# A change to a kernel

A Trainium2 kernel in raw Bass. Each change is traced through the code before it is run; then its result is given, and at the end why.

## The inputs

From the reference program:

~~~python
kernel_name = 'mk_adaln_d2_jaxref_r8_750dd2'
~~~

The reference program's inputs, by name, type and shape:

~~~text
L0_attn_x: float32 [16, 256, 128]
L0_attn_A: float32 [16]
L0_attn_W_b: float32 [16, 128]
L0_attn_b_b: float32 [16]
L0_attn_W_c: float32 [128, 16]
L0_attn_b_c: float32 [128]
L0_attn_D: float32 [128]
L0_attn_W_t: float32 [1, 128]
L0_attn_b_t: float32 [1]
L0_attn_W_o: float32 [128, 128]
L0_attn_b_o: float32 [128]
L0_ffn_gate_weight: float32 [8, 128]
L0_ffn_gate_up_proj: float32 [8, 256, 128]
L0_ffn_down_proj: float32 [8, 128, 128]
L0_ffn_similarity_matrix: float32 [8, 8]
L0_c: float32 [16, 128]
L0_wmod: float32 [128, 768]
L1_attn_w_q: float32 [128, 128]
L1_attn_w_k: float32 [128, 128]
L1_attn_w_v: float32 [128, 128]
L1_attn_w_o: float32 [128, 128]
L1_attn_rel_emb: float32 [65, 8]
L1_ffn_Wr1: float32 [128, 32]
L1_ffn_br1: float32 [32]
L1_ffn_Wr2: float32 [32, 8]
L1_ffn_br2: float32 [8]
L1_ffn_Ws1: float32 [128, 512]
L1_ffn_bs1: float32 [512]
L1_ffn_Ws2: float32 [512, 128]
L1_ffn_bs2: float32 [128]
L1_ffn_We1: float32 [8, 128, 512]
L1_ffn_be1: float32 [8, 512]
L1_ffn_We2: float32 [8, 512, 128]
L1_ffn_be2: float32 [8, 128]
L1_c: float32 [16, 128]
L1_wmod: float32 [128, 768]
~~~

## The kernel

This version passes the check below. Parts that the changes do not touch are left out, as marked.

~~~python
from contextlib import ExitStack
import concourse.bass as bass
from concourse import mybir
F32 = mybir.dt.float32
BF16 = mybir.dt.bfloat16
U32 = mybir.dt.uint32
ALU = mybir.AluOpType
ACT = mybir.ActivationFunctionType
AX = mybir.AxisListType.X
P = 128
B, S, D = 16, 256, 128
TOK = B * S
NT = TOK // P
CH = 512
NC = TOK // CH
TPC = CH // P
N = 16
H, HD = 16, 8
REL = 32
EPS = 1e-5
NEG = -1e18
E = 8
# ... lines 23 to 25 left out
THRESHOLD = 0.7
RANK_AT = 2
NP = B // 2
HS = 2 * H
QH = H // 4
PH = HS // 4
BLK = S // REL
BX = 2 * REL - 1
BQ = 2 * REL
BG = 8
PQ = S + P
PX = PQ + REL
RING = 5
HALF = 12
VW = HD + 1
LOWEST = -3e38
W1W = I1 + I1 + KB1 + D
OB = I1 + I1 + KB1
GT = 256
UT = 4
NG = (2 * TOK + E * (GT - 1)) // GT
FULL = (NG - 1) // UT
LAST = NG - FULL * UT
RW = D + 1
KT = TOK // GT
GROUPS = 4
GC = NC // GROUPS
GN = GC * TPC
GE = GN * E
AREA = E * TOK
SPARE = NG - 2 * TOK // GT
PADR = (E + SPARE) * GT
def build(nc, A, out):
    ctx = ExitStack()
    with ctx:
        def sb(name, shape, dt=F32):
            return ctx.enter_context(nc.sbuf_tensor("sb_" + name, shape, dt))
        def sem(name):
            return ctx.enter_context(nc.semaphore(name))
        bank = [ctx.enter_context(nc.psum_tensor(f"bank{i}", [P, 512], F32)) for i in range(8)]
        def scratch(name, shape, dt=F32):
            return nc.dram_tensor(name, shape, dt).ap()
        X = sb("X", [P, NT, D])
        GATE = sb("GATE", [P, 2, B, D])
# ... lines 70 to 74 left out
        MOD = sb("MOD", [P, 2, 6, B])
        GG = sb("GG", [B, 4, D])
        GT1 = sb("GT1", [B, 4, D])
        ST = sb("ST", [P, NT, 6])
        MV = sb("MV", [P, NT, 2])
        RSTD = sb("RSTD", [P, NT])
        SD = sb("SD", [P, NT])
        XN = sb("XN", [P, 2, TPC, D])
        epsc = sb("epsc", [P, 1])
        TMP = sb("TMP", [P, 2, CH])
        ARENA = 154 * 1024 // 4
        arena = sb("arena", [P, ARENA])
        class Region:
            def __init__(self, at=0):
                self.at = at
            def take(self, n, dt=F32):
                words = n if dt == F32 else (n + 1) // 2
                v = arena[:, self.at:self.at + words]
                self.at += words
                assert self.at <= ARENA, self.at * 4
                return v if dt == F32 else v.bitcast(BF16)
        R = Region()
        hT = R.take(TOK)
        ACC = R.take(NT * D).rearrange("p (t d) -> p t d", t=NT)
        dense_base = R.at
        R = Region(dense_base)
# ... lines 101 to 111 left out
        ZM = R.take(8 * D).rearrange("p (b o) -> p b o", b=8)
        EZ = R.take(2 * S).rearrange("p (h t) -> p h t", h=2)
        SIG = R.take(2 * S).rearrange("p (h t) -> p h t", h=2)
        AE = R.take(2 * S).rearrange("p (h t) -> p h t", h=2)
        BU = R.take(2 * S).rearrange("p (h t) -> p h t", h=2)
        HSC = R.take(2 * S).rearrange("p (h t) -> p h t", h=2)
        scan_end = R.at
        R = Region(dense_base)
# ... lines 120 to 122 left out
        NE = NT * E
        def table(n=NE):
            return R.take(n)
        LG, PR, EQ, OH1, OH2, CD, WT = [table().rearrange("p (t e) -> p t e", t=NT) for _ in range(7)]
        m1, m2, ssum, idx, w1, w2 = [table(NT) for _ in range(6)]
        cnt, pm = table(E), table(E)
        sm, smq, smc = [table(E * E).rearrange("p (i j) -> p i j", i=E) for _ in range(3)]
        bs, bj, cnd, emap = [table(E) for _ in range(4)]
        MM = table(E * E).rearrange("p (i j) -> p i j", i=E)
        WD = R.take(NE).rearrange("p (e t) -> p e t", e=E)
        wstep = R.take(2 * NT).rearrange("p (s t) -> p s t", s=2)
        moe_base = R.at
        W0 = R.take(2 * 3 * F0).rearrange("p (s n) -> p s n", s=2)
        SG = R.take(2 * CH).rearrange("p (s n) -> p s n", s=2)
# ... lines 137 to 139 left out
        R = Region(moe_base)
# ... lines 141 to 143 left out
        RT1 = R.take(2 * CH).rearrange("p (s n) -> p s n", s=2)
        rowid = R.take(2 * NT).rearrange("p (k t) -> p k t", k=2)
        steps = R.take(2 * 64).rearrange("p (k n) -> p k n", k=2)
        below = R.take(P)
        restart = R.take(GE)
        reach = R.take(E * KT).rearrange("p (e k) -> p e k", e=E)
        ME, IN, EX = [R.take(NE).rearrange("p (g e t) -> p g e t", g=GROUPS, e=E) for _ in range(3)]
# ... lines 151 to 153 left out
        cmp, cmpd = [R.take(64 * E) for _ in range(2)]
        dest = [R.take(NT).bitcast(U32) for _ in range(2)]
        texp, tbase = [R.take(NG) for _ in range(2)]
        texpu, tbaseu = [R.take(NG).bitcast(U32) for _ in range(2)]
        ROWS = [R.take(NT * RW).rearrange("p (t n) -> p t n", t=NT) for _ in range(2)]
# ... lines 159 to 162 left out
        R = Region(moe_units)
        HMT = R.take(2 * KB1 * GT).rearrange("p (s k n) -> p s k n", s=2, k=KB1)
        XR = R.take(UT * 2 * RW).rearrange("p (s r n) -> p s r n", s=UT, r=2)
        rid = R.take(UT * 2).rearrange("p (s r) -> p s r", s=UT).bitcast(U32)
        XT = R.take(2 * GT).rearrange("p (s n) -> p s n", s=2)
        YS = R.take(UT * GT).rearrange("p (s r n) -> p s r n", s=UT, r=2)
        YG = [r.rearrange("p t n -> p (t n)")[:, 0:NT * D].rearrange("p (t n) -> p t n", t=NT) for r in ROWS]
        R = Region(dense_base)
# ... lines 171 to 176 left out
        QR = R.take(2 * CH).rearrange("p (s n) -> p s n", s=2)
        KR = R.take(2 * CH).rearrange("p (s n) -> p s n", s=2)
        HI = R.take(4 * CH, BF16).rearrange("p (s w n) -> p s w n", s=2, w=2)
        LO = R.take(4 * CH, BF16).rearrange("p (s w n) -> p s w n", s=2, w=2)
        VT = R.take(2 * TPC * H * VW).rearrange("p (s t n) -> p s t n", s=2, t=TPC)
        before_attention = max(R.at, scan_end, moe0_end)
        R = Region(0)
        BH, BL = [[R.take(P // 2 * BQ, BF16).rearrange("p (m q) -> p m q", q=BQ) for _ in range(2)] for _ in range(2)]
        PT = R.take(HS * PX).rearrange("p (h q) -> p h q", h=HS)
        early = R.at
        assert early >= before_attention
        QG, KG = [[R.take(PH * S, BF16).rearrange("p (g q) -> p g q", g=PH) for _ in range(2)] for _ in range(2)]
        GTf = R.take(BX + REL + 1)
        GTB = R.take(BX + REL + 1, BF16)
        GT4 = R.take(4 * (BX + REL + 1), BF16).rearrange("p (x a) -> p x a", a=4)
        groups = R.take(4)
        VS = R.take(TPC * H * VW).rearrange("p (t h v) -> p t h v", t=TPC, h=H)
# ... lines 194 to 198 left out
        NM = R.take(2 * 32, BF16).rearrange("p (c n) -> p c n", c=2)
        CTS = [TMP[:, 0, :], TMP[:, 1, :]] + [XN[:, k, :, :].rearrange("p t d -> p (t d)") for k in range(2)]
        RS = R.take(2 * HS * REL).rearrange("p (m a) -> p m a", a=REL // 2)
        half_mask = R.take(1)
        attn_end = R.at
        R = Region(0)
        C1 = R.take(TOK)
        R1 = R.take(TOK)
        R = Region(early)
        DN = R.take(CH)
        DR = R.take(CH)
        DN7, DR7 = R.take(CH), R.take(CH)
        CX = R.take(2 * CH).rearrange("p (s n) -> p s n", s=2)
# ... lines 212 to 254 left out
        s_dn = [sem("s_dn0"), sem("s_dn1")]
        s_acc = [sem("s_acc0"), sem("s_acc1")]
        s_ws = [sem("s_ws0"), sem("s_ws1")]
        s_wp = sem("s_wp")
        s_pj = sem("s_pj")
        s_rot = sem("s_rot")
        s_qr = sem("s_qr")
        s_hi = sem("s_hi")
        s_lo = sem("s_lo")
        s_v = sem("s_v")
        s_qst = [sem("s_qst0"), sem("s_qst1")]
        s_r0 = sem("s_r0")
        s_gt = sem("s_gt")
        s_gt0 = sem("s_gt0")
        s_y0 = sem("s_y0")
        s_x0 = sem("s_x0")
        s_zero = sem("s_zero")
        s_din = sem("s_din")
        s_din7 = sem("s_din7")
        s_cr = sem("s_cr")
        s_tab = sem("s_tab")
        s_tb = sem("s_tb")
        s_in = [sem("s_in0"), sem("s_in1")]
        s_vin = sem("s_vin")
        s_gen = sem("s_gen")
        s_bh = sem("s_bh")
        s_bl = sem("s_bl")
        s_r1 = sem("s_r1")
        s_mx = sem("s_mx")
        s_mc = sem("s_mc")
        s_tm = sem("s_tm")
        s_nm = sem("s_nm")
        s_mr = sem("s_mr")
        s_r2 = sem("s_r2")
        s_ex = sem("s_ex")
        s_nb = sem("s_nb")
        s_pv = sem("s_pv")
        s_pe = sem("s_pe")
        s_rl = sem("s_rl")
        s_re = sem("s_re")
        s_cst = [sem("s_cst0"), sem("s_cst1")]
        s_rst = sem("s_rst")
        s_cin = [sem(f"s_cin{k}") for k in range(3)]
        s_wo = sem("s_wo")
        s_dr = sem("s_dr")
        s_db = sem("s_db")
        s_cx = sem("s_cx")
        s_out = sem("s_out")
        s_one = sem("s_one")
        s_rh = sem("s_rh")
        s_relu = sem("s_relu")
        s_pad = sem("s_pad")
        s_back = sem("s_back")
        s_rows = sem("s_rows")
        s_ids = sem("s_ids")
        s_tot = sem("s_tot")
        s_rank = sem("s_rank")
        s_dest = sem("s_dest")
        s_disp = sem("s_disp")
        s_sw = sem("s_sw")
        s_sup = sem("s_sup")
        s_sact = sem("s_sact")
        s_sdn = sem("s_sdn")
        s_sout = sem("s_sout")
        s_res = sem("s_res")
        s_ew = [sem(f"s_ew{k}") for k in range(UT)]
        s_xr = [sem(f"s_xr{k}") for k in range(UT)]
        s_xp = sem("s_xp")
        s_xt = sem("s_xt")
        s_ys = sem("s_ys")
        s_yo = [sem(f"s_yo{k}") for k in range(UT)]
        s_yl = [sem(f"s_yl{c}") for c in range(NC)]
        s_turn = sem("s_turn")
        s_y1 = sem("s_y1")
        s_y2 = sem("s_y2")
        s_fin = sem("s_fin")
        block = ctx.enter_context(nc.Block())
        def rank_bank(g):
            return bank[2 if g < 2 else 7]
        def chunk(ap, c):
            return ap[:, c * CH:(c + 1) * CH]
        def wait(eng, s, v):
            if isinstance(v, int) and v <= 0:
                return
            eng.wait_ge(s, v)
        @block.sync
        def _(sp):
            n = [0]
            def const(dst, src):
                sp.dma_start(dst, src).then_inc(s_const, 16)
                n[0] += 1
            sp.dma_start(cT[:, :, :], A["cT"]).then_inc(s_cw, 16)
            sp.dma_start(wmod[:, :, :], A["wmod"]).then_inc(s_cw, 16)
            for c in range(NC):
                sp.dma_start(X[:, c * TPC:(c + 1) * TPC, :],
                             A["x"][c * CH:(c + 1) * CH, :].rearrange("(t p) d -> p t d", p=P)).then_inc(s_x[c], 16)
            const(ident[:, :], A["ident"])
            const(WBpad[:, 112:128], A["wbT"])
            const(WTpad[:, 112:128], A["wt16"])
            const(Wcr[:, :], A["wc8"])
            const(WoT[:, :], A["woT0"])
            const(small[:, 0:1], A["bb8"])
            const(small[:, 1:2], A["A8"])
            const(small[:, 2:3], A["bt"])
            const(small[:, 3:4], A["Dv"])
            const(bcol[:, :], A["bc"])
            const(borow[0:1, :], A["bo"])
            const(blockmask[:, :], A["blockmask"])
            assert n[0] == 12
            for dst, src in ((relk[:, :, :], A["relk"]), (GTf[:, :], A["gt"]), (rel0r[:, :], A["rel0r"]),
                             (rel0c[:, :], A["rel0c"]), (half_mask[:, :], A["lowrows"]), (groups[:, :], A["groups"]),
                             (qD[:, 3 * HD:32, :], A["qrows"]), (kD[:, 3 * HD:32, :], A["krows"])):
                sp.dma_start(dst, src).then_inc(s_tab, 16)
            sp.wait_ge(s_gg, 1)
            sp.dma_start(gD.rearrange("g b f -> b g f"), GG[:, :, :]).then_inc(s_gst, 16)
            sp.wait_ge(s_gst, 16)
            sp.dma_start(GATE[:, :, :, :].rearrange("p g b f -> p (g b f)"),
# ... lines 372 to 380 left out
            def w0_load(e, k):
                sp.dma_start(W0[:, k, :], A["w0"][e]).then_inc(s_w[0][k], 16)
# ... lines 383 to 394 left out
            def load_pair(i, k):
                at = i * CH
                for dst, src in ((QG[k], qD), (KG[k], kD)):
                    sp.dma_start(dst[:, :, :].rearrange("p (m s) q -> p m (s q)", s=2),
                                 src.rearrange("(m a) r t -> (a r) m t", a=4)[:, :, bass.ds(at, CH)]
                                 ).then_inc(s_in[k], 16)
# ... lines 401 to 417 left out
            def load_values(i):
                wait(sp, s_pv, i * 4)
                sp.dma_start(VS[:, :, :, :].rearrange("p t h v -> p t (h v)"),
                             vD[bass.ds(i * CH, CH), :].rearrange("(t p) n -> p t n", p=P)).then_inc(s_vin, 16)
            def move_maxima(i, k, half):
                sp.wait_ge(s_nm, 2 * i + half + 1)
                sp.dma_start(QG[k][25:P:32, 4 * half:4 * half + 4, :], NM[:, half, :]).then_inc(s_mr, 16)
            def store_values(i):
                for w in range(4):
                    s, hb = w % 2, w // 2
                    sp.wait_ge(s_pe, i * 4 + w + 1)
                    at = i * CH + s * S
                    for j in (3, 2, 1, 0):
                        src = CTS[w][32 * j:32 * j + VW, :].rearrange("v (g q) -> v g q", g=2)
                        sp.dma_start(
                            cD.rearrange("(g j v) t -> j v g t", g=4, j=4)[j, :, 2 * hb:2 * hb + 2, bass.ds(at, S)],
                            src).then_inc(s_cst[w % 2], 16)
            def store_relative(i):
                sp.wait_ge(s_re, i * 4 + 4)
                for s in range(2):
                    for t in (1, 0):
                        for j in range(4):
                            for c in range(2):
                                at = i * CH + s * S + t * P + 32 * j + 16 * c
                                sp.dma_start(
                                    rD.rearrange("(h d) t -> d h t", h=H)[:, :, bass.ds(at, REL // 2)],
                                    RS[32 * j + HD * c:32 * j + HD * c + HD, :, :]
                                    .rearrange("d (h s t c) a -> d h s t c a", s=2, t=2, c=2)
                                    [:, :, s, t, c, :]).then_inc(s_rst, 16)
            def pair_moves(i, k, last=False):
                if not last:
                    sp.wait_ge(s_r2, i * 24)
                    load_pair(i + 1, 1 - k)
                store_values(i - 1)
                move_maxima(i, k, 0)
                move_maxima(i, k, 1)
                load_values(i)
                store_relative(i - 1)
            load_values(0)
            load_pair(1, 1)
            move_maxima(0, 0, 0)
            move_maxima(0, 0, 1)
            for i in range(1, NP):
                pair_moves(i, i % 2, last=i == NP - 1)
            sp.wait_ge(s_r2, 24 * NP)
            for s, k in ((s_cst[0], 16 * 8), (s_cst[1], 16 * 8), (s_rst, 16 * 32)):
                sp.wait_ge(s, k * (NP - 1))
            part = (NP - 1) * CH
            values = cD.rearrange("(h v) t -> h v t", v=VW)
            sp.dma_start(DN[0:H * (NP - 1), :], values[:, HD, 0:part].rearrange("h (c t) -> c h t", c=NP - 1)
                         ).then_inc(s_din, 16)
            sp.dma_start(selp[:, :, :], A["selp"]).then_inc(s_wo, 16)
            sp.dma_start(woT1[:, :], A["woT1"]).then_inc(s_wo, 16)
            for k, (lo, hi) in enumerate(((0, 2 * CH), (2 * CH, part))):
                sp.dma_start(C1[:, lo:hi], values[:, 0:HD, lo:hi]).then_inc(s_cin[k], 16)
                sp.dma_start(R1[:, lo:hi], rD[:, lo:hi]).then_inc(s_cin[k], 16)
            store_values(NP - 1)
            for k in range(2):
                sp.wait_ge(s_cst[k], 16 * 8 * NP)
            sp.dma_start(DN7[0:H, :], values[:, HD, part:TOK]).then_inc(s_din7, 16)
            sp.dma_start(chunk(C1, NP - 1), values[:, 0:HD, part:TOK]).then_inc(s_cin[2], 16)
            store_relative(NP - 1)
            sp.wait_ge(s_rst, 16 * 32 * NP)
            sp.dma_start(chunk(R1, NP - 1), chunk(rD, NP - 1)).then_inc(s_cin[2], 16)
            for dst, src in ((Wr1[:, :], A["wr1"]), (Wr2[0:33, :], A["wr2"]), (br1[0:32, :], A["br1"]),
                             (iota[:, :], A["iota"])):
                sp.dma_start(dst, src).then_inc(s_wm[1], 16)
            for dst, src in ((rowid[:, :, :], A["rowid"]), (steps[:, :, :], A["steps"]), (below[:, :], A["below"]),
                             (restart[:, :], A["restart"]), (reach[:, :, :], A["reach"])):
                sp.dma_start(dst, src).then_inc(s_wm[1], 16)
            sp.wait_ge(s_yr, 2 * NC)
            sp.dma_start(W1S[:, :], A["w1s"]).then_inc(s_sw, 16)
            def load_tile(j, k):
                at = sp.value_load(tbaseu[0:1, bass.ds(j, 1)], min_val=0, max_val=AREA + (SPARE - 1) * GT)
                sp.dma_start(XR[:, k, :, :], xsD[bass.ds(at, GT), :].rearrange("(r p) n -> p r n", p=P)
                             ).then_inc(s_xr[k], 16)
                e = sp.value_load(texpu[0:1, bass.ds(j, 1)], min_val=0, max_val=E - 1)
                sp.dma_start(W1[:, k, :], A["w1"][bass.ds(e, 1)].rearrange("o p n -> p (o n)")).then_inc(s_ew[k], 16)
            sp.wait_ge(s_dest, 2 * GROUPS + 1)
            sp.wait_ge(s_sdn, NC)
            sp.wait_ge(s_disp, 16 * 2 * NT)
            for k in range(UT):
                load_tile(k, k)
            def next_tiles(i, n):
                for k in range(n):
                    sp.wait_ge(s_ys, i * UT - UT + k + 1)
                    load_tile(i * UT + k, k)
            with sp.Fori(1, FULL) as i:
                next_tiles(i, UT)
            next_tiles(FULL, LAST)
            for k in range(UT):
                sp.wait_ge(s_yo[k], 32 * (FULL + (k < LAST)))
            for c in range(NC):
                for k in range(2):
                    at = k * TOK + c * CH
                    sp.dma_start(YG[k][:, c * TPC:(c + 1) * TPC, :],
                                 yD[at:at + CH, :].rearrange("(t p) d -> p t d", p=P)).then_inc(s_yl[c], 16)
            for c in range(NC):
                sp.wait_ge(s_fin, c + 1)
                sp.dma_start(out[c * CH:(c + 1) * CH, :].rearrange("(t p) d -> p t d", p=P),
                             X[:, c * TPC:(c + 1) * TPC, :]).then_inc(s_out, 16)
            sp.wait_ge(s_out, 16 * NC)
        @block.gpsimd
        def _(pool):
            nc.gpsimd.memset(WBpad[:, 0:112], 0.0)
            nc.gpsimd.memset(WBpad[:, 128:240], 0.0)
            nc.gpsimd.memset(WTpad[:, 0:112], 0.0)
            nc.gpsimd.memset(WTpad[:, 128:240], 0.0)
            nc.gpsimd.memset(ones[:, :], 1.0).then_inc(s_set, 1)
            nc.gpsimd.memset(ACC[:, :, :], 0.0).then_inc(s_zero, 1)
            def residual(c, u):
                pool.wait_ge(s_gt, u + 1)
                xs = X[:, c * TPC:(c + 1) * TPC, :].rearrange("p t f -> p (t f)")
                nc.gpsimd.tensor_tensor(xs, xs, TMP[:, c % 2, :], ALU.add).then_inc(s_yr, 1)
            for c in range(NC):
                residual(c, c)
            for c in range(NC):
                pool.wait_ge(s_acc[0], (E - 1) * NC + c + 1)
                t4 = TMP[:, c % 2, :].rearrange("p (b t f) -> p b t f", b=2, t=2)
                a4 = ACC[:, c * TPC:(c + 1) * TPC, :].rearrange("p (b t) f -> p b t f", b=2)
                for b in range(2):
                    gate = GATE[:, 1, 2 * c + b, :].unsqueeze(1).to_broadcast([P, 2, D])
                    ins = nc.gpsimd.tensor_tensor(t4[:, b], a4[:, b], gate, ALU.mult)
                ins.then_inc(s_gt0, 1)
                pool.wait_ge(s_gt0, c + 1)
                xs = X[:, c * TPC:(c + 1) * TPC, :].rearrange("p t f -> p (t f)")
                nc.gpsimd.tensor_tensor(xs, xs, TMP[:, c % 2, :], ALU.add).then_inc(s_r0, 1)
            for c in range(NC):
                k = c % 2
                pool.wait_ge(s_rot, 5 * c + 2)
                wait(pool, s_lo, 2 * (c - 1))
                nc.gpsimd.tensor_tensor(QR[:, k, :], RT_1[:, 0, :], RT_2[:, 0, :], ALU.add).then_inc(s_qr, 1)
                if c >= 2:
                    pool.wait_ge(s_qst[k], 16 * 7 * (c // 2))
                for w, src in ((0, QR), (1, KR)):
                    pool.wait_ge(s_hi, 2 * c + w + 1)
                    nc.gpsimd.tensor_tensor(LO[:, k, w, :], src[:, k, :], HI[:, k, w, :], ALU.subtract
                                            ).then_inc(s_lo, 1)
            def neighbours(i):
                pool.wait_ge(s_ex, i * 24 + 20)
                nc.gpsimd.tensor_copy(PT[P - REL:P, :, PQ:PX], PT[P - REL:P, :, P:P + REL]).then_inc(s_nb, 1)
                pool.wait_ge(s_ex, i * 24 + 24)
                nc.gpsimd.tensor_copy(PT[0:REL, :, PQ:PX], PT[0:REL, :, S:S + REL]).then_inc(s_nb, 1)
            pool.wait_ge(s_ex, 1)
            nc.gpsimd.memset(PT[REL:2 * REL, :, PQ:PX], 0.0)
            nc.gpsimd.memset(PT[2 * REL:3 * REL, :, PQ:PX], 0.0)
            for i in range(NP):
                neighbours(i)
                pool.wait_ge(s_nb, 2 * i + 2)
            def join(c):
                pool.wait_ge(s_cin[0 if c < 2 else 1 if c < NC - 1 else 2], 32)
                nc.gpsimd.tensor_tensor(chunk(C1, c), chunk(C1, c), chunk(R1, c), ALU.add).then_inc(s_cr, 1)
            for c in range(NC - 1):
                join(c)
                if c >= 3:
                    residual(c - 3, NC + c - 3)
            for c in (NC - 4, NC - 3):
                residual(c, NC + c)
            join(NC - 1)
            for c in (NC - 2, NC - 1):
                residual(c, NC + c)
            pool.wait_ge(s_yr, 2 * NC)
            nc.gpsimd.memset(RT1[32:33, :, :], 1.0).then_inc(s_one, 1)
            pool.wait_ge(s_pad, 16 * (E + 1))
            pool.wait_ge(s_ids, 1)
            for g in range(GROUPS):
                pool.wait_ge(s_rows, 2 * GC * (g + 1))
                for k in range(2):
                    pool.wait_ge(s_dest, 2 * g + k + 1)
                    for t in range(g * GN, (g + 1) * GN):
                        nc.gpsimd.indirect_dma_start(
                            xsD[:, :], bass.IndirectOffsetOnAxis(ap=dest[k][:, t:t + 1], axis=0),
                            ROWS[k][:, t, :], None).then_inc(s_disp, 16)
            def results_out(j, k):
                pool.wait_ge(s_ys, j + 1)
                pool.sem_inc(s_turn, 1)
                for r in range(2):
                    nc.gpsimd.indirect_dma_start(
                        yD[:, :], bass.IndirectOffsetOnAxis(ap=rid[:, k, r:r + 1], axis=0),
                        YS[:, k, r, :], None).then_inc(s_yo[k], 16)
            with pool.Fori(0, FULL) as i:
                for k in range(UT):
                    results_out(i * UT + k, k)
            for k in range(LAST):
                results_out(FULL * UT + k, k)
            pool.wait_ge(s_lg, GROUPS + 3)
            for c in range(NC):
                pool.wait_ge(s_yl[c], 32)
                cs = slice(c * TPC, (c + 1) * TPC)
                nc.gpsimd.tensor_tensor(YG[1][:, cs, :], YG[1][:, cs, :],
                                        w2[:, cs].unsqueeze(2).to_broadcast([P, TPC, D]), ALU.mult).then_inc(s_y2, 1)
        @block.scalar
        def _(act):
            act.wait_ge(s_cw, 32)
            nc.scalar.activation(scT[:, :, :], cT[:, :, :], ACT.Silu).then_inc(s_cm, 1)
            def layer_norm(n, then=None):
                l, first = n // 2, 3 * (n % 2)
                act.wait_ge(s_mv, (n + 1) * NC)
                nc.scalar.activation(SD[:, :], MV[:, :, 1], ACT.Sqrt, bias=epsc[:, :]).then_inc(s_sd, 1)
                for c in range(NC):
                    act.wait_ge(s_tr, n * NC + c + 1)
                    for s in range(2):
                        b = 2 * c + s
                        ins = nc.scalar.activation(hT[:, b * S:(b + 1) * S], bank[c % 2][:, s * S:(s + 1) * S],
                                                   ACT.Identity, scale=MOD[:, l, first + 1, b:b + 1],
                                                   bias=MOD[:, l, first, b:b + 1])
                    ins.then_inc(s_hT, 1)
                    if then:
                        then(c)
            layer_norm(0)
            for h in range(2):
                act.wait_ge(s_ssm, h + 1)
                nc.scalar.activation(EZ[:, h, :], bank[2 + h][:, S:2 * S], ACT.Exp, scale=-1.0,
                                     bias=small[:, 4:5]).then_inc(s_ez, 1)
            for h in range(2):
                act.wait_ge(s_sig, h + 1)
                nc.scalar.activation(AE[:, h, :], SIG[:, h, :], ACT.Exp, scale=small[:, 5:6],
                                     bias=small[:, 6:7]).then_inc(s_ae, 1)
            layer_norm(1)
            act.wait_ge(s_lg, 1)
            nc.scalar.activation(PR[:, :, :], LG[:, :, :], ACT.Exp).then_inc(s_el, 1)
            def moe0(i, first):
                for j in range(2 * NC):
                    u = i * 2 * NC + j
                    act.wait_ge(s_up[0], u + 1)
                    wait(act, s_hm, u - 1)
                    nc.scalar.activation(SG[:, j % 2, :], bank[j % 2][:, :], ACT.Silu).then_inc(s_act[0], 1)
            moe0(0, True)
            with act.Fori(1, E // 2) as i:
                moe0(i, False)
            layer_norm(2)
# ... lines 649 to 655 left out
            def relative_out(i):
                for w in range(4):
                    act.wait_ge(s_rl, i * 4 + w + 1)
                    if w == 0:
                        wait(act, s_rst, i * 16 * 32)
                    nc.scalar.copy(RS[:, :, 4 * w:4 * w + 4],
                                   bank[5 + w % 2][:, :].rearrange("p (m x) -> p m x", x=4)).then_inc(s_re, 1)
            def values_out(i):
                for w in range(4):
                    act.wait_ge(s_pv, i * 4 + w + 1)
                    wait(act, s_cst[w % 2], 16 * 8 * i)
                    nc.scalar.copy(CTS[w], bank[5 + w % 2][:, :]).then_inc(s_pe, 1)
# ... lines 668 to 688 left out
            def relu(c):
                if c >= 0:
                    act.wait_ge(s_rh, c + 1)
                    wait(act, s_m1, c)
                    nc.scalar.activation(RT1[0:32, c % 2, :], bank[3][0:32, :], ACT.Relu, bias=br1[0:32, :]
                                         ).then_inc(s_relu, 1)
            act.wait_ge(s_wm[1], 16 * 9)
            def rows_out(c):
                act.wait_ge(s_back, c + 1)
                for k in range(2):
                    nc.scalar.copy(ROWS[k][:, c * TPC:(c + 1) * TPC, 0:D],
                                   bank[4 + c % 2][:, :].rearrange("p (t d) -> p t d", t=TPC)).then_inc(s_rows, 1)
            def shares(g):
                ts = slice(g * GN, (g + 1) * GN)
                act.wait_ge(s_lg, g + 2)
                nc.scalar.activation(PR[:, ts, :], LG[:, ts, :], ACT.Exp).then_inc(s_el, 1)
            def routed(c):
                if c >= 1:
                    relu(c - 1)
                    rows_out(c - 1)
                if c in (4, 6):
                    shares((c - 4) // 2)
# ... lines 711 to 722 left out
            def hidden(j, k):
                wait(act, s_dn[1], j - 1)
                for b in range(KB1):
                    act.wait_ge(s_up[1], 2 * j + b // 2 + 1)
                    nc.scalar.activation(HMT[:, k % 2, b, :], bank[2 * (k % 2) + b // 2][:, b % 2 * GT:(b % 2 + 1) * GT],
                                         ACT.Silu, bias=W1[:, k, 2 * I1 + b:2 * I1 + b + 1]).then_inc(s_act[1], 1)
# ... lines 729 to 736 left out
            for c in range(NC):
                act.wait_ge(s_yl[c], 32)
                for t in range(TPC):
                    T = c * TPC + t
# ... lines 741 to 743 left out
        def _(dve):
            chain = [0]
            def link(ins):
                chain[0] += 1
                ins.then_inc(s_dv, 1)
                dve.wait_ge(s_dv, chain[0])
            v = nc.vector
            def statistics(c):
                for t in range(TPC):
                    ins = v.bn_stats(ST[:, c * TPC + t, :], X[:, c * TPC + t, :])
                link(ins)
                for t in range(TPC):
                    ins = v.bn_aggr(MV[:, c * TPC + t, :], ST[:, c * TPC + t, :])
                ins.then_inc(s_mv, 1)
# ... lines 758 to 787 left out
            def normalise(n, then=None):
                dve.wait_ge(s_sd, n + 1)
                link(v.reciprocal(RSTD[:, :], SD[:, :]))
                for c in range(NC):
                    wait(dve, s_tr, n * NC + c - 1)
                    for t in range(TPC):
                        T = c * TPC + t
                        ins = v.tensor_scalar(XN[:, c % 2, t, :], X[:, T, :], MV[:, T, 0:1], RSTD[:, T:T + 1],
                                              ALU.subtract, ALU.mult)
                    ins.then_inc(s_xn, 1)
                    if then:
                        then(c)
            def gated(c, src, g, u0):
                wait(dve, s_yr, u0 + c - 1 if c >= 2 else 0)
                t4 = TMP[:, c % 2, :].rearrange("p (b t f) -> p b t f", b=2, t=2)
                for b in range(2):
                    gate = GATE[:, g, 2 * c + b, :].unsqueeze(1).to_broadcast([P, 2, D])
                    ins = v.tensor_tensor(t4[:, b], src[:, b], gate, ALU.mult)
                ins.then_inc(s_gt, 1)
            def add_gated(c, src, g, done):
                t4 = TMP[:, c % 2, :].rearrange("p (b t f) -> p b t f", b=2, t=2)
                for b in range(2):
                    gate = GATE[:, g, 2 * c + b, :].unsqueeze(1).to_broadcast([P, 2, D])
                    ins = v.tensor_tensor(t4[:, b], src[:, b], gate, ALU.mult)
                link(ins)
                xs = X[:, c * TPC:(c + 1) * TPC, :].rearrange("p t f -> p (t f)")
                ins = v.tensor_tensor(xs, xs, TMP[:, c % 2, :], ALU.add)
                ins.then_inc(done, 1)
            normalise(0)
            dve.wait_ge(s_gld, 16)
# ... lines 818 to 843 left out
            def bc_e(a):
                return a.unsqueeze(2).to_broadcast([P, NT, E])
            def iota_t(n):
                return iota[:, :].unsqueeze(1).to_broadcast([P, n, E])
            def bc_n(a, n):
                return a.unsqueeze(2).to_broadcast([P, n, E])
            def pick(values, best, onehot, ts, n):
                eq = EQ[:, ts, :]
                link(v.tensor_reduce(best[:, ts], values[:, ts, :], AX, ALU.max))
                link(v.tensor_tensor(eq, values[:, ts, :], bc_n(best[:, ts], n), ALU.is_lt))
                link(v.scalar_tensor_tensor(out=eq, in0=eq, scalar=float(E), in1=iota_t(n), op0=ALU.mult, op1=ALU.add))
                link(v.tensor_reduce(idx[:, ts], eq, AX, ALU.min))
                return v.tensor_tensor(onehot[:, ts, :], iota_t(n), bc_n(idx[:, ts], n), ALU.is_equal)
            def softmax_shift(m, ts, n):
                lg = (bank[6 + ts.start // GN % 2] if m else bank[6])[:, 0:n * E].rearrange("p (t e) -> p t e", t=n)
                link(v.tensor_reduce(m1[:, ts], lg, AX, ALU.max))
                v.tensor_tensor(LG[:, ts, :], lg, bc_n(m1[:, ts], n), ALU.subtract).then_inc(s_lg, 1)
            def softmax_end(ts, n):
                link(v.tensor_reduce(ssum[:, ts], PR[:, ts, :], AX, ALU.add))
                link(v.reciprocal(ssum[:, ts], ssum[:, ts]))
                link(v.tensor_tensor(PR[:, ts, :], PR[:, ts, :], bc_n(ssum[:, ts], n), ALU.mult))
            def second(ts, n):
                link(v.tensor_tensor(CD[:, ts, :], PR[:, ts, :], OH1[:, ts, :], ALU.subtract))
                link(v.scalar_tensor_tensor(out=CD[:, ts, :], in0=OH1[:, ts, :], scalar=-4.0, in1=CD[:, ts, :],
                                            op0=ALU.mult, op1=ALU.add))
                link(pick(CD, m2, OH2, ts, n))
            normalise(1)
            dve.wait_ge(s_wm[0], 16 * 3)
            dve.wait_ge(s_cnt, NC)
            every = slice(0, NT)
            softmax_shift(0, every, NT)
            dve.wait_ge(s_el, 1)
            softmax_end(every, NT)
            link(pick(PR, m1, OH1, every, NT))
            v.tensor_reduce(cnt[:, :], OH1[:, :, :].rearrange("p t e -> p e t"), AX, ALU.add).then_inc(s_oh, 1)
            second(every, NT)
            link(v.tensor_tensor(ssum[:, :], m1[:, :], m2[:, :], ALU.add))
            link(v.tensor_scalar(ssum[:, :], ssum[:, :], 1e-12, None, ALU.max))
# ... lines 882 to 905 left out
            link(v.tensor_tensor(MM[:, :, :], emap[:, :].unsqueeze(2).to_broadcast([P, E, E]), iotaj, ALU.is_equal))
            w4 = cmp4[:, :].rearrange("p (e t i) -> p e t i", e=E, t=NT)
            link(v.tensor_tensor(w4, WT[:, :, :].unsqueeze(1).to_broadcast([P, E, NT, E]),
                                 MM[:, :, :].rearrange("p i e -> p e i").unsqueeze(2).to_broadcast([P, E, NT, E]),
                                 ALU.mult))
            link(v.tensor_reduce(WD[:, :, :], w4, AX, ALU.add))
            def accumulate(m, u, j, src):
                c = j % NC
                dve.wait_ge(s_dn[m], u + 1)
                wait(dve, s_acc[m], u - NC + 1 + (NC if m else 0))
                for t in range(TPC):
                    T = c * TPC + t
                    ins = v.scalar_tensor_tensor(out=ACC[:, T, :], in0=src[:, t * D:(t + 1) * D],
                                                 scalar=wstep[:, (j // NC) % 2, T:T + 1], in1=ACC[:, T, :],
                                                 op0=ALU.mult, op1=ALU.add)
                ins.then_inc(s_acc[m], 1)
            def step_weights(m, i, table, e0, n):
                wait(dve, s_acc[m], e0)
                ins = v.tensor_copy(wstep[:, 0:n, :], table)
                ins.then_inc(s_ws[m], 1)
# ... lines 926 to 941 left out
            def statistics0(c):
                dve.wait_ge(s_r0, c + 1)
                statistics(c)
# ... lines 945 to 991 left out
            def bias_out(i, k, banks):
                for g in banks:
                    at = slice(8 * g, 8 * g + 8)
                    src = bank[5 + g % 2][:, :].rearrange("p (m x) -> p m x", x=8)
                    dve.wait_ge(s_gen, i * BG + g + 1)
                    v.tensor_copy(BH[k][:, :, at], src).then_inc(s_bh, 1)
                    dve.wait_ge(s_bh, i * BG + g + 1)
                    v.tensor_tensor(BL[k][:, :, at], src, BH[k][:, :, at], ALU.subtract).then_inc(s_bl, 1)
            def maxima(i, banks):
                for r in banks:
                    half, part, a = r // HALF, r % HALF // 4, r % 4
                    at = 16 * half + 4 * a
                    dst = MX0[:, at + 2 * part:at + 2 * part + 2, :] if part < 2 else MX1[:, at:at + 4, :]
                    dve.wait_ge(s_r1, i * 24 + r + 1)
                    v.tensor_reduce(dst.rearrange("p h b -> p (h b)"),
                                    bank[r % RING][:, :].rearrange("p (b c) -> p b c", c=32), AX, ALU.max,
                                    apply_transpose=True).then_inc(s_mx, 1)
            def join_halves(i, half):
                h = slice(16 * half, 16 * half + 16)
                dve.wait_ge(s_mx, i * 24 + HALF * (half + 1))
                v.tensor_tensor(MX0[:, h, 4:8], MX0[:, h, 4:8], MX1[:, h, :], ALU.max).then_inc(s_mc, 1)
            def row_maxima(i, half):
                dve.wait_ge(s_tm, 2 * i + half + 1)
                wait(dve, s_mr, i * 32 - 16 + 16 * half)
                v.tensor_reduce(NM[:, half, :], bank[7][:, half * P:(half + 1) * P].rearrange("p (g c) -> p c g", g=4),
                                AX, ALU.max, negate=True).then_inc(s_nm, 1)
            def pair_maxima(i, k, last=False):
                maxima(i, range(0, HALF))
                join_halves(i, 0)
                maxima(i, range(HALF, 16))
                row_maxima(i, 0)
                maxima(i, range(16, 24))
                join_halves(i, 1)
                if not last:
                    bias_out(i + 1, 1 - k, range(0, 1))
                row_maxima(i, 1)
                if not last:
                    bias_out(i + 1, 1 - k, range(1, BG))
# ... lines 1030 to 1056 left out
            def choose(g):
                ts = slice(g * GN, (g + 1) * GN)
                dve.wait_ge(s_m1, 1 + GC * (g + 1))
                softmax_shift(1, ts, GN)
                dve.wait_ge(s_el, g + 2)
                softmax_end(ts, GN)
                link(pick(PR, m1, OH1, ts, GN))
                second(ts, GN)
                link(v.tensor_tensor(ME[:, g, :, :].rearrange("p e t -> p t e"), OH1[:, ts, :], OH2[:, ts, :], ALU.add))
                link(v.tensor_tensor_scan(IN[:, g, :, :].rearrange("p e t -> p (e t)"), restart[:, :],
                                          ME[:, g, :, :].rearrange("p e t -> p (e t)"), 0.0, ALU.mult, ALU.add))
                v.tensor_tensor(cum[:, g + 1, :].unsqueeze(2), cum[:, g, :].unsqueeze(2), IN[:, g, :, GN - 1:GN], ALU.add)
                v.tensor_copy(tot[:, g, :].unsqueeze(2), IN[:, g, :, GN - 1:GN]).then_inc(s_tot, 1)
                link(v.tensor_tensor(EX[:, g, :, :], IN[:, g, :, :], ME[:, g, :, :], ALU.subtract))
            def destinations(g):
                ts = slice(g * GN, (g + 1) * GN)
                dve.wait_ge(s_rank, g + 1)
                first = rank_bank(g)[:, GE:GE + E]
                link(v.tensor_tensor(EX[:, g, :, :], EX[:, g, :, :], first.unsqueeze(2).to_broadcast([P, E, GN]), ALU.add))
                for k, oh in ((0, OH1), (1, OH2)):
                    if k:
                        dve.wait_ge(s_dest, 2 * g + 1)
                    link(v.tensor_tensor(EQ[:, ts, :], oh[:, ts, :], EX[:, g, :, :].rearrange("p e t -> p t e"), ALU.mult))
                    link(v.tensor_reduce(idx[:, ts], EQ[:, ts, :], AX, ALU.add))
                    v.tensor_copy(dest[k][:, ts], idx[:, ts]).then_inc(s_dest, 1)
            def routing(c):
                if c == 4:
                    choose(0)
                elif c == 6:
                    destinations(0)
                    choose(1)
            dve.wait_ge(s_wm[1], 16 * 9)
            for k in range(2):
                ins = v.tensor_copy(ROWS[k][:, :, D:RW], rowid[:, k, :].unsqueeze(2))
            ins.then_inc(s_ids, 1)
            link(v.tensor_scalar(cum[:, 0, :], iota[:, :], float(TOK // P), None, ALU.mult))
# ... lines 1093 to 1129 left out
            def tile_in(j, k):
                dve.wait_ge(s_xp, j + 1)
                if not isinstance(j, int) or j >= UT:
                    dve.wait_ge(s_yo[k], 32 * (j // UT) if isinstance(j, int) else step[0] * 32 + (32 if k < step[1] else 0))
                v.tensor_copy(rid[:, k, :].unsqueeze(2), XR[:, k, :, D:RW])
                wait(dve, s_up[1], 2 * (j - 1))
                v.tensor_copy(XT[:, k % 2, :], bank[4 + k % 2][:, 0:GT]).then_inc(s_xt, 1)
            def results(j, k):
                dve.wait_ge(s_dn[1], j + 1)
                v.tensor_tensor(YS[:, k, :, :], bank[6 + k % 2][:, 0:GT].rearrange("p (r n) -> p r n", r=2),
                                W1[:, k, OB:OB + D].unsqueeze(1).to_broadcast([P, 2, D]), ALU.add).then_inc(s_ys, 1)
# ... lines 1141 to 1165 left out
        def _(pe):
# ... lines 1167 to 1182 left out
            def layer_norm(n, then=None):
                for c in range(NC):
                    pe.wait_ge(s_xn, n * NC + c + 1)
                    wait(pe, s_hT, n * NC + c - 1)
                    if n == 0 and c == 0:
                        pe.wait_ge(s_gg, 1)
                    for t in range(TPC):
                        ins = nc.tensor.transpose(bank[c % 2][:, t * P:(t + 1) * P], XN[:, c % 2, t, :], ident[:, :])
                    ins.then_inc(s_tr, 1)
                    if then:
                        then(c)
# ... lines 1194 to 1203 left out
            for c in range(NC):
                pe.wait_ge(s_hs, c // 4 + 1)
                wait(pe, s_gt, c - 1)
                for t in range(TPC):
                    T = c * TPC + t
# ... lines 1209 to 1214 left out
            def logits0(c):
                pe.wait_ge(s_hT, NC + c + 1)
                for T in range(c * TPC, (c + 1) * TPC):
                    ins = mm(bank[6][:, T * E:(T + 1) * E], hT[:, T * P:(T + 1) * P], gateT[:, :], start=True, stop=True)
                ins.then_inc(s_cnt, 1)
# ... lines 1220 to 1225 left out
            def down0(u, j):
                k = (j // NC) % 2
                pe.wait_ge(s_hm, u + 1)
                wait(pe, s_acc[0], u - 1)
                for t in range(TPC):
                    ins = mm(bank[4 + j % 2][:, t * D:(t + 1) * D], HM0[:, j % 2, t * P:(t + 1) * P],
                             W0[:, k, 2 * F0:3 * F0], start=True, stop=True)
                ins.then_inc(s_dn[0], 1)
# ... lines 1234 to 1251 left out
            for c in range(NC):
# ... lines 1253 to 1258 left out
                for t in range(TPC):
                    T = c * TPC + t
# ... lines 1261 to 1281 left out
            def scores(i, rnd, k, part):
# ... lines 1283 to 1311 left out
                for r in range(first, first + 4):
                    add_bias(r, BH[k], rnd == 1, s_r1)
                    if rnd == 2:
                        add_bias(r, BL[k], True, s_r2)
            def add_bias(r, src, last, done):
                half, part, a = r // HALF, r % HALF // 4, r % 4
                t, n, q = (0, 2, S) if part < 2 else (1, 4, P)
                g = 4 * half + 2 * part if part < 2 else 4 * half
                dst = bank[r % RING][:, :].rearrange("p (h q) -> p h q", q=q)
                for b in range(4):
                    w = min(BQ, q - 32 * b)
                    ins = mm(dst[32 * b:32 * b + 32, :, 32 * b:32 * b + w], identb[:, 32 * a:32 * a + 32],
                             src[:, :, :].rearrange("p (g b) q -> p g b q", g=PH)[:, g:g + n, 4 * t + b, 0:w],
                             start=False, stop=last, skip_group_check=True)
                if last:
                    ins.then_inc(done, 1)
            def transpose_maxima(i, half):
                pe.wait_ge(s_mc, 2 * i + half + 1)
                wait(pe, s_nm, 2 * i + half)
                nc.tensor.transpose(bank[7][:, half * P:(half + 1) * P],
                                    MX0[:, half * H:(half + 1) * H, :].rearrange("p h b -> p (h b)"), ident[:, :]
                                    ).then_inc(s_tm, 1)
# ... lines 1334 to 1434 left out
            def back(c):
                if c >= 2:
                    pe.wait_ge(s_rows, 2 * (c - 1))
                for t in range(TPC):
                    T = c * TPC + t
                    ins = nc.tensor.transpose(bank[4 + c % 2][:, t * P:(t + 1) * P], hT[:, T * P:(T + 1) * P],
                                              ident[:, :])
                ins.then_inc(s_back, 1)
            def ranks(g):
                pe.wait_ge(s_tot, g + 1)
                at = rank_bank(g)[:, GE:GE + E]
                mm(at, below[:, :], tot[:, g, :], start=True, stop=False, skip_group_check=True)
                ins = mm(at, ones[:, :], cum[:, g, :], start=False, stop=True, skip_group_check=True)
                if g == GROUPS - 1:
                    at = rank_bank(g)[:, GE + E:GE + 2 * E]
                    ins = mm(at, ones[:, :], cum[:, GROUPS, :], start=True, stop=True, skip_group_check=True)
                ins.then_inc(s_rank, 1)
            def route(c):
# ... lines 1453 to 1460 left out
                if c >= 2:
# ... lines 1462 to 1465 left out
                    for t in range(TPC):
                        T = (c - 2) * TPC + t
                        ins = mm(bank[6 + g % 2][:, T % GN * E:(T % GN + 1) * E], RT1[0:33, (c - 2) % 2, t * P:(t + 1) * P],
                                 Wr2[0:33, :], start=True, stop=True, skip_group_check=True)
                    ins.then_inc(s_m1, 1)
# ... lines 1471 to 1499 left out
            def transpose_tile(j, k, arrived):
                pe.wait_ge(s_xr[k], arrived)
                wait(pe, s_xt, j - 1)
                for r in range(2):
                    ins = nc.tensor.transpose(bank[4 + k % 2][:, r * P:(r + 1) * P], XR[:, k, r, 0:D], ident[:, :])
                ins.then_inc(s_xp, 1)
            def up_tile(j, k, arrived):
                pe.wait_ge(s_xt, j + 1)
                pe.wait_ge(s_ew[k], arrived)
                for b in range(KB1):
                    if b % 2 == 0:
                        wait(pe, s_act[1], (j - 2) * KB1 + b + 2)
                    ins = mm(bank[2 * (k % 2) + b // 2][:, b % 2 * GT:(b % 2 + 1) * GT], W1[:, k, b * P:(b + 1) * P],
                             XT[:, k % 2, :], start=True, stop=True, skip_group_check=True)
                    if b % 2:
                        ins.then_inc(s_up[1], 1)
            def down_tile(j, k):
                pe.wait_ge(s_act[1], (j + 1) * KB1)
                wait(pe, s_ys, j - 1)
                for r in range(2):
                    for b in range(KB1):
                        ins = mm(bank[6 + k % 2][:, r * D:(r + 1) * D], HMT[:, k % 2, b, r * P:(r + 1) * P],
                                 W1[:, k, I1 + b * D:I1 + (b + 1) * D], start=(b == 0), stop=(b == KB1 - 1),
                                 skip_group_check=True)
                ins.then_inc(s_dn[1], 1)
# ... lines 1525 to 1543 left out
_SHAPE = (16, 256, 128)
def constants():
# ... lines 1546 to 1548 left out
    k["below"] = np.triu(np.ones((P, P), dtype=np.float32), 1)
    token = (np.arange(NT)[None, :] * P + np.arange(P)[:, None]).astype(np.float32)
    k["rowid"] = np.stack([token, token + np.float32(TOK)], axis=1)
    count = np.arange(64, dtype=np.float32)
    k["steps"] = np.tile(np.stack([count, count * np.float32(GT)])[None], (P, 1, 1))
    k["padding"] = np.zeros((PADR, RW), dtype=np.float32)
    k["padding"][:, D] = 2 * TOK + np.arange(PADR)
    k["restart"] = np.tile((np.arange(GE) % GN != 0).astype(np.float32), (P, 1))
    reach = np.arange(E, dtype=np.float32)[:, None] * np.float32(TOK) + np.arange(KT, dtype=np.float32) * np.float32(GT)
    k["reach"] = np.tile(reach[None], (P, 1, 1))
    k["blockmask"] = np.repeat(np.eye(8, dtype=np.float32), N, axis=0)
    k["iota"] = np.tile(np.arange(E, dtype=np.float32), (P, 1))
# ... lines 1561 to 1580 left out
    cos, sin = np.tile(cos, (H, 1)), np.tile(sin, (H, 1))
# ... lines 1582 to 1584 left out
def kernel(**inputs):
# ... lines 1586 to 1590 left out
    L = {}
# ... lines 1592 to 1596 left out
    L["wc8"] = np.tile(a["L0_attn_W_c"], (1, 8))
    L["woT0"] = a["L0_attn_W_o"].T
    L["bb8"] = np.tile(a["L0_attn_b_b"], 8)[:, None]
    L["A8"] = np.tile(a["L0_attn_A"], 8)[:, None]
    L["bt"] = np.tile(a["L0_attn_b_t"], P)[:, None]
# ... lines 1602 to 1605 left out
    L["sim"] = np.tile(a["L0_ffn_similarity_matrix"][None], (P, 1, 1))
# ... lines 1607 to 1613 left out
    L["rel0"] = np.tile(rel[0], H)[:, None]
    L["rel0r"] = np.tile(rel[0][None], (P, 1))
# ... lines 1616 to 1623 left out
    L["gt"] = np.tile(np.concatenate([gt, gt, gt, mask, rest], axis=0), (4, 1))
    L["rel0c"] = np.tile(np.concatenate([rel[0], rel[0], rel[0], np.zeros(8, np.float32)]), 4)[:, None]
# ... lines 1626 to 1638 left out
    for name, v in L.items():
# ... lines 1640 to 1646 left out
        args[name] = nc.dram_tensor(f"in_{name}", v.shape, dt, kind="ExternalInput").ap()
    out = nc.dram_tensor("out_dram", (TOK, D), F32, kind="ExternalOutput").ap()
# ... lines 1649 to 1652 left out
~~~

## The check

Each version is built for the chip and then run in the instruction-level simulator with its race detector on. The run must end, and the outputs must be finite and agree with the reference within bounds. A version can fail by a data race, a semaphore race, a deadlock, NaN or inf, wrong values, a read of memory that it has not written, or a refusal by the build. The simulator fills memory that was never written with NaN and refuses most reads of bytes that still belong to an earlier tile.

## Change 1, to the kernel above

~~~diff
--- before.py
+++ after.py
@@ -585,6 +585,9 @@
                 for k in range(2):
                     pool.wait_ge(s_dest, 2 * g + k + 1)
                     for t in range(g * GN, (g + 1) * GN):
+                        done = (2 * g + k) * GN + t - g * GN
+                        if done >= 2:
+                            pool.wait_ge(s_disp, 16 * (done - 1))
                         nc.gpsimd.indirect_dma_start(
                             xsD[:, :], bass.IndirectOffsetOnAxis(ap=dest[k][:, t:t + 1], axis=0),
                             ROWS[k][:, t, :], None).then_inc(s_disp, 16)
~~~

### Trace

1. The diff has one hunk, in the pool block's dispatch loop.
   - It adds a Python integer `done = (2 * g + k) * GN + t - g * GN`.
   - For `done >= 2` it adds `pool.wait_ge(s_disp, 16 * (done - 1))` before the indirect DMA.
   - The only semaphore touched is `s_disp`. No buffer, bank, shape or DMA operand changes: `xsD`, `dest[k]` and `ROWS[k]` are addressed as before.

2. Constants. TOK = 16*256 = 4096, NT = 32, CH = 512, NC = 8, TPC = 4, GROUPS = 4, GC = 2, GN = 8. For g=0, k=0, t runs 0..7 and `done` is 0..7. For g=0, k=1 it is 8..15. For g=1, k=0, t is 8..15 and `done` = 16 + t - 8 = 16..23. For g=3, k=1, t is 24..31 and `done` = 56..63. So `done` equals the number of dispatch DMAs already issued, with no gap or repeat, across 64 = 2*NT transfers.

3. Can a wait ask for more than the issued DMAs can deliver? At `done`=2 the wait is 16 and 32 has been issued. At `done`=30 it is 464 against 480. At `done`=63 it is 992 against 1008. The target is always one DMA below what is issued, and those transfers need nothing from later pool instructions. `sp.wait_ge(s_disp, 16 * 2 * NT)` is 1024 and is still reached. No deadlock follows.

4. Does the new blocking hold up another engine in a cycle? Pool's waits in this loop are on `s_rows` and `s_dest`. `destinations(g)` on the vector queue waits for `s_dest, 2 * g + 1`, produced by its own copies, and for `s_rank`. `rows_out` in its printed lines waits for `s_back`. None of these waits on `s_disp`, so the delay on pool closes no cycle. Part of `route` is left out, but step 3 needs no progress from it.

5. Does the new wait identify a DMA? All 64 transfers use `.then_inc(s_disp, 16)` on one semaphore.
   - Trip `done`=0: DMA 0 is issued with no wait.
   - Trip `done`=1: DMA 1 is issued with no wait. Both are in flight, and nothing on pool orders DMA 1's issue after DMA 0's completion.
   - Trip `done`=2: pool waits for `s_disp >= 16`. DMA 0 can supply 16; DMA 1 can supply 16; so can a mixture such as 9 engines of one and 7 of the other.

6. Could the shared gpsimd queue order them? The Trainium skill's page on DMA (bandwidth and descriptors) says each of the 16 engines posts its own +1, that the engines finish independently, and that two DMAs in flight sharing one semaphore can satisfy a wait for the earlier one before it has landed. It asks for one semaphore per in-flight slot. Nothing orders completions across the 16 engines, so being issued by one queue does not fix which increments meet the value 16. The suspicion stands.

7. Middle trip: `done`=30 waits for 464 = 16*29 with DMAs 0..29 issued (480 in all). Any 464 of those 480 may satisfy it, so DMA 28 or DMA 29 may be the incomplete one. The ambiguity repeats at every group, since `s_dest` and `s_rows` waits do not order the DMAs' completions. At `done`=63 the value 992 has the same character against 1008.

8. How were DMA waits arranged here before the change? The old consumer of `s_disp` waits for 1024, the sum of every increment, which only the full set can meet. `s_yo[k]`, `s_xr[k]`, `s_cin[k]` and `s_yl[c]` are split by slot or chunk. The new wait is of another kind: a partial count with a later transfer already outstanding.

9. Does the ambiguity damage data? The loop writes no source buffer: `ROWS[k]` and `dest[k]` are not reused on the strength of the partial wait, and the loads from `xsD` sit behind 1024. So the values stay right and no new memory race arises. The check, however, also runs a race detector over semaphores, where the ambiguous wait is itself the fault.

10. Weighing. Operands are legal, counts are reachable and data ordering is intact. The one fault is `s_disp >= 16` at `done`=2, which increments of DMA 0 or DMA 1 can meet on any schedule where both are in flight. The forecast is a semaphore race at that first partial wait. The remaining doubt is whether the simulator treats transfers of one gpsimd queue as completing in order.

Verdict before the run: it fails with a semaphore race (chance of passing: 17 in 100).

### Result

The version failed with a semaphore race.

~~~text
SemaphoreRace: Pool (I-1374) waits for semaphore $212 s_disp >= 16, which can be met by Pool (I-1368) (incremented it to 16) and also by Pool (I-1371) (incremented it to 32): on hardware the wait may pass after either.
~~~

## Trying a fix

Step 5 found it: at `done` = 2 the wait `s_disp >= 16` (I-1374) has two DMAs outstanding, done 0 (I-1368, to 16) and done 1 (I-1371, to 32). Each wait here can instead count every transfer already issued; waiting before each pair does so and keeps the two-transfer bound.

~~~diff
--- before.py
+++ after.py
@@ -587,6 +587,6 @@
                     for t in range(g * GN, (g + 1) * GN):
                         done = (2 * g + k) * GN + t - g * GN
-                        if done >= 2:
-                            pool.wait_ge(s_disp, 16 * (done - 1))
+                        if done >= 2 and done % 2 == 0:
+                            pool.wait_ge(s_disp, 16 * done)
                         nc.gpsimd.indirect_dma_start(
                             xsD[:, :], bass.IndirectOffsetOnAxis(ap=dest[k][:, t:t + 1], axis=0),
~~~

At even `done`, exactly `done` transfers have been issued, so 16 * done needs all their increments and the next pair's increments come after the wait. At most two transfers stay in flight. The last partial wait is 992 after 62 transfers, and the sync engine's 1024 remains reachable. No semaphore or buffer is added. The residual risk is a second fault hidden by the first, likely small, as the data ordering was already intact. Chance of passing: 95 in 100.

The patched version passed the check.

The run confirms that the race on `s_disp` is gone in the simulator and that no second fault shows; the patched version was not run on a chip. The patch cures the fault with somewhat more order than needed. The try says that the patch keeps the two-transfer bound, but change 1 meant that bound without setting it: its partial counts may leave increments of more than two transfers missing. The patch makes the bound hold. At every even `done` both outstanding transfers must land, so the overlap from one pair to the next is given up.

## Why change 1 failed

The deciding rule is that the full set of increments issued on a semaphore identifies its transfers, while a partial count does not when an increment that it leaves out is ordered neither after the wait nor after the increments that it counts. The increments of DMA 1 are ordered in neither way against the wait for 16. That this matters rests on the message and on the Trainium skill's page on DMA. Before the change the only printed wait on `s_disp` was `sp.wait_ge(s_disp, 16 * 2 * NT)`, which needs every increment.

On a chip. The early wait could pass after the wrong transfer, but no printed line reuses `ROWS`, `dest` or `xsD` on its strength, and the wait for 1024 still demands everything. The data would likely be right (not run); here only the checker objects.

The trace in hindsight. Steps 5 and 6 decided it, and both hold.

Step 7 can be carried further: by the per-engine counting that step 6 cites, the missing 16 increments may be spread over several earlier DMAs as well, since the preceding waits are ambiguous too.

The result settles the doubt in step 10 for this wait: the race detector does not take the increments of these two transfers of one Pool queue as landing in order.

To carry over. When a throttle adds a wait on a partial count of a DMA semaphore, check that every increment the count leaves out is ordered after the wait or after the increments that it counts. If one is not, wait for all that were issued, or give each in-flight slot its own semaphore.
